# A change to a kernel

A Trainium2 kernel in raw Bass. Each change is traced through the code before it is run; then its result is given, and at the end why.

## The inputs

From the reference program:

~~~python
kernel_name = 'mk_flamingo_gated_d2_seqx_r8_2c9d9b'
~~~

The reference program's inputs, by name, type and shape:

~~~text
x: float32 [2, 512, 128]
ctx_768: float32 [2, 32, 96]
g_xattn: float32 [2]
g_ffn: float32 [2]
L0_xattn_ln1_g: float32 [128]
L0_xattn_ln1_b: float32 [128]
L0_xattn_ln2_g: float32 [96]
L0_xattn_ln2_b: float32 [96]
L0_xattn_Wq: float32 [128, 128]
L0_xattn_bq: float32 [128]
L0_xattn_Wk: float32 [96, 128]
L0_xattn_bk: float32 [128]
L0_xattn_Wv: float32 [96, 128]
L0_xattn_bv: float32 [128]
L0_xattn_Wo: float32 [128, 128]
L0_xattn_bo: float32 [128]
L0_ffn_router_w: float32 [8, 128]
L0_ffn_w1: float32 [8, 128, 128]
L0_ffn_w2: float32 [8, 128, 128]
L1_xattn_Wq: float32 [128, 512]
L1_xattn_Wk: float32 [96, 512]
L1_xattn_Wv: float32 [96, 512]
L1_xattn_Wo: float32 [512, 128]
L1_xattn_bo: float32 [128]
L1_ffn_w_gate: float32 [128, 8]
L1_ffn_b_gate: float32 [8]
L1_ffn_W1: float32 [8, 128, 512]
L1_ffn_b1: float32 [8, 512]
L1_ffn_W2: float32 [8, 512, 128]
L1_ffn_b2: float32 [8, 128]
~~~

## The kernel

This version passes the check below. Parts that the changes do not touch are left out, as marked.

~~~python
import concourse.bass as bass
from concourse import mybir
from contextlib import ExitStack
P = 128
EPS = 1e-05
HALF_RANGE = 2048
ALU = mybir.AluOpType
ACT = mybir.ActivationFunctionType
AX = mybir.AxisListType
F32 = mybir.dt.float32
F16 = mybir.dt.float16
I32 = mybir.dt.int32
U32 = mybir.dt.uint32
EARLY = (("ident", 128), ("ctx", 96), ("ctxT", 64), ("gates", 4), ("vecs", 7), ("mask4", 4), ("mask2", 2),
         ("wk0", 128), ("wv0", 128), ("wq0T", 128), ("wo0", 128), ("bo0", 128), ("bo1", 128))
LATE = (("routerT", 8), ("w_gate", 8), ("b_gate", 8), ("before", 128), ("iota8", 8),
        ("before8", 64), ("thresholds", 64), ("tile_starts", 88), ("row_expert", 1))
def offsets(table):
    at, out = 0, {}
    for name, width in table:
        out[name] = (at, at + width)
        at += width
    return out, at
def gated_blocks_kernel(nc, A, out):
    B, N, D = A["x"].shape
    NC, DC = 32, 96
    K = N // P
    T = B * K
    J = B * NC
    X = 8
    H1, HD = 8, 64
    C1 = H1 * HD // P
    F1 = 512
    M1 = F1 // P
    TS = K + X - 1
    S = TS * P
    GROUPS = ((0, 1), (1, 3), (3, 7), (7, 11))
    NG, GW = len(GROUPS), 4
    assert GROUPS[-1][1] == TS
    BR = 32 + X
    SC0, SC1 = float(D) ** -0.5, float(HD) ** -0.5
    assert S <= HALF_RANGE
    with ExitStack() as ctx:
        def sb(name, shape, dt=F32):
            return ctx.enter_context(nc.sbuf_tensor(name, shape, dt))
        bank = [ctx.enter_context(nc.psum_tensor(f"bank{i}", [P, 512], F32)) for i in range(8)]
# ... lines 47 to 50 left out
        def E(name, rows=P):
            a, b = eo[name]
            return early[0:rows, a:b]
        def Lt(name, rows=P):
            a, b = lo_[name]
            return late[0:rows, a:b]
# ... lines 57 to 59 left out
        zTh = sb("zT_hi", [P, B, N], F16)
        zTl = sb("zT_lo", [P, B, N], F16)
        st = sb("stats", [P, T, 6])
        mv = sb("mean_var", [P, T, 2])
        va = sb("var_eps", [P, T])
        rs = sb("rstd", [P, T])
# ... lines 66 to 94 left out
        pTh = sb("probsT_hi", [P, 2, 512], F16)
        pTl = sb("probsT_lo", [P, 2, 512], F16)
# ... lines 97 to 104 left out
        NW = 4
# ... lines 106 to 109 left out
        b12s = sb("b12_hi_lo", [BR, F1 + D], F16)
        sel = sb("tile_is_expert", [BR, B, TS], F16)
# ... lines 112 to 114 left out
        lg = sb("logits", [P, T, X])
# ... lines 116 to 136 left out
        tex = sb("tile_expert", [BR, TS])
        texi = sb("tile_expert_int", [1, B * TS], I32)
        diag = sb("pos_diag", [P, T, P], F16)
        posr = sb("pos_row", [P, B * N], F16)
        iotas = sb("slot_row", [P, S], F16)
        slotc = sb("slot_col", [P, TS])
        zh = sb("z_hi", [P, T, D], F16)
        zl = sb("z_lo", [P, T, D], F16)
        G = w1[:, :, :].rearrange("p a n -> p (a n)").bitcast(F16)[:, 0:T * S].rearrange("p (k s) -> p k s", k=T)
        zsh, zsl = pTh, pTl
        Q = sb("return_onehot", [P, 2, N], F16)
        yT = sb("returned_T", [P, N])
        yhl = sb("sorted_out", [P, 2, 2, D], F16)
        made = {}
        def s(name):
            if name not in made:
                made[name] = ctx.enter_context(nc.semaphore(name))
            return made[name]
        block = ctx.enter_context(nc.Block())
        def tok(a, b):
            return a[b].rearrange("(p k) d -> p k d", k=K)
        def half(t, b):
            return t[:, b * K:(b + 1) * K]
        def bc(a, shape):
            return a.unsqueeze(len(a.shape)).to_broadcast(shape)
        UW = X * P // 2
        W1S = 16
        w0f, w0hf, w0lf = (t[:, :, :].rearrange("p a n -> p (a n)") for t in (w0, w0h, w0l))
        w1f = w1[:, :, :].rearrange("p a n -> p (a n)")
        W1W = F1
        assert W1S == 2 * X
        def w1_part(i, part):
            return w1s[:, i % X, i // X, part, :]
        def on_pool(g, k):
            return k in ((), (), (2, 3), range(K))[g] if g < NG else g > NG
        def slots(g):
            return GROUPS[g % NG][0] * P, GROUPS[g % NG][1] * P
        GATHER = {0: (2, 0, 2), 1: (2, 2, 4), 3: (3, 0, 2), 4: (3, 2, 4), 8: (4, 0, 4), 9: (5, 0, 4),
                  11: (6, 0, 2), 12: (6, 2, 4), 14: (7, 0, 2), 15: (7, 2, 4)}
        SORTED = {2: 2, 5: 3, 9: 4, 10: 5, 13: 6, 16: 7}
        TILES = B * TS
        def group_end(g):
            return g // NG * TS + GROUPS[g % NG][1]
        group_of = [g for g in range(B * NG) for _ in range(*GROUPS[g % NG])]
        def gather_onehot(eng, g, k):
            a, b = slots(g)
            t = g // NG * K + k
            return eng.tensor_scalar(G[:, t, a:b], iotas[:, a:b], pos[:, t:t + 1], None, ALU.is_equal)
        def onehots_made(pool_side, g, k):
            return sum(on_pool(i, j) == pool_side for i in range(g + 1) for j in range(K) if (i, j) <= (g, k))
        turned_bank = (bank[0], bank[4])
        h1b, y1b = (bank[2], bank[6]), (bank[3], bank[7])
        W1EARLY = 4
        def gated_on_act(u):
            return u % 2 == 0
        def gated_count(u):
            return sum(gated_on_act(i) == gated_on_act(u) for i in range(u + 1))
        score_bank = (bank[6], bank[6], bank[3], bank[2])
        probs_bank = (bank[7], bank[7], bank[4], bank[5])
        out_bank = (bank[0], bank[2], bank[6], bank[7])
        logit_bank = {(1, 0): bank[6], (1, 1): bank[7], (3, 0): bank[0], (3, 1): bank[1]}
        def rank_ps(b):
            return bank[b][:, 128:128 + (K + 1) * X]
        def out1_ps(q):
            return out_bank[q][:, 0:2 * D]
        @block.sync
        def _(sp):
            sp.dma_start(early[:, 0:eo["wk0"][0]], A["early"][:, 0:eo["wk0"][0]]).then_inc(s("early_in"), 16)
            sp.dma_start(half(x, 0), tok(A["x"], 0)).then_inc(s("x_in0"), 16)
# ... lines 206 to 228 left out
        def _(pool):
# ... lines 230 to 236 left out
            def slot_numbers(i):
                w = S // 4
                return pool.iota(iotas[:, i * w:(i + 1) * w], [[1, w]], base=i * w, channel_multiplier=0, allow_small_or_imprecise_dtypes=True)
            def rstd(i, b):
                pool.wait_ge(s("var"), i * B + b + 1)
                pool.tensor_tensor(half(rs, b), half(va, b), half(nhalf, b), ALU.pow).then_inc(s("rstd"), 1)
            def low_part(dst, src, hi, a, n):
                return pool.tensor_tensor(dst[:, a:a + n], src[:, a:a + n], hi[:, a:a + n], ALU.subtract)
            def w1_lo(i):
                pool.wait_ge(s("w1_hi"), i + 1)
                pool.tensor_tensor(w1_part(i, 1), w1f[:, i * W1W:(i + 1) * W1W], w1_part(i, 0), ALU.subtract).then_inc(s("w1_lo"), 1)
            slot_numbers(0)
            rstd(0, 0)
# ... lines 250 to 252 left out
            slot_numbers(3)
            pool.iota(slotc[:, :], [[P, TS]], base=0, channel_multiplier=1, allow_small_or_imprecise_dtypes=True).then_inc(s("iotas"), 1)
            for i in range(4):
                pool.wait_ge(s("w0_hi"), i + 1)
# ... lines 257 to 260 left out
            def collect(u):
                b = u // X
                pool.wait_ge(s("y_gated_act" if gated_on_act(u) else "y_gated_dve"), gated_count(u))
                if u:
                    pool.wait_ge(s("x2"), u)
                pool.tensor_tensor(half(x, b), half(x, b), yg[:, u % 2, :].rearrange("p (k d) -> p k d", k=K), ALU.add).then_inc(s("x2"), 1)
# ... lines 267 to 278 left out
            def z_lo(b):
                pool.wait_ge(s("z_hi"), b + 1)
                pool.tensor_tensor(half(zl, b), half(z, b), half(zh, b), ALU.subtract).then_inc(s("z_lo"), 1)
            def onehots(b):
                pool.wait_ge(s("pos"), b + 1)
                for g in range(b * NG, (b + 1) * NG):
                    for k in range(K):
                        if on_pool(g, k):
                            gather_onehot(pool, g, k).then_inc(s("onehot_pool"), 1)
            z_lo(0)
            rstd(3, 1)
            pool.wait_ge(s("w1_lo"), W1S)
            onehots(0)
            z_lo(1)
            onehots(1)
        @block.scalar
        def _(act):
            a = nc.scalar
            act.wait_ge(s("early_in"), 16)
            a.activation(tg[:, :], E("gates"), ACT.Tanh).then_inc(s("tanh"), 1)
            def zT_hi(i, b):
                act.wait_ge(s("zT_ps"), i * B + b + 1)
                a.copy(zTh[:, b, :], bank[b][:, :]).then_inc(s("zT_hi"), 1)
            def hi(dst, src, **kw):
                return a.activation(dst, src, ACT.Copy, **kw)
            def w0_hi(i):
                if i == 0:
                    act.wait_ge(s("w0_in"), 16)
                a.copy(w0hf[:, i * UW:(i + 1) * UW], w0f[:, i * UW:(i + 1) * UW]).then_inc(s("w0_hi"), 1)
            def w1_hi(i):
                if i % (W1S // 2) == 0:
                    act.wait_ge(s(f"w1_in{i // (W1S // 2)}"), 16)
                a.copy(w1_part(i, 0), w1f[:, i * W1W:(i + 1) * W1W]).then_inc(s("w1_hi"), 1)
            def exp0(b):
                act.wait_ge(s("shift0"), b + 1)
                a.activation(pr[:, b, 0:P], sd[:, b, 0:P], ACT.Exp, scale=SC0).then_inc(s("exp0"), 1)
            def probs0_hi(b):
                act.wait_ge(s("pT0_ps"), b + 1)
                a.copy(pTh[:, b, 0:P], bank[2 + b][:, P:2 * P]).then_inc(s("pT0_hi"), 1)
            def lexp(i, b):
                act.wait_ge(s("lshift"), i * B + b + 1)
                a.activation(half(ex, b), half(ls, b), ACT.Exp).then_inc(s("lexp"), 1)
            zT_hi(0, 0)
            act.wait_ge(s("kq0_ps"), 1)
            a.copy(kq0[:, :], bank[5][:, 0:J]).then_inc(s("kq0"), 1)
            act.wait_ge(s("c0_ps"), 1)
            a.copy(c0h[:, :, :, :], bank[7][0:1, 256:256 + J].rearrange("p (b j) -> p b j", b=B).unsqueeze(2).to_broadcast([1, B, 4, NC])).then_inc(s("c0_hi"), 1)
            zT_hi(0, 1)
            w0_hi(0)
# ... lines 328 to 346 left out
            act.wait_ge(s("kq1_ps"), 1)
            a.copy(kq1h[:, :, :].rearrange("p b (h j) -> p h b j", h=H1), bank[5][:, :].rearrange("p (h b j) -> p h b j", h=H1, b=B)).then_inc(s("kq1_hi"), 1)
            act.wait_ge(s("vo1_ps"), 1)
            a.activation(vo1h[:, :, :, :].rearrange("p b g d -> p (b g d)"), bank[4][:, :], ACT.Copy, scale=tg[:, 1:2]).then_inc(s("vo1_hi"), 1)
# ... lines 351 to 355 left out
            def hidden0(u):
                act.wait_ge(s("h_ps"), u + 1)
                if u >= 2:
                    act.wait_ge(s("y_ps"), u - 1)
                a.activation(hh[:, u % 2, :], bank[2 + u % 2][:, :], ACT.Relu).then_inc(s("h_hi"), 1)
            def gated(u):
                e, b = u % X, u // X
                act.wait_ge(s("y_ps"), u + 1)
                if u >= 2:
                    act.wait_ge(s("x2"), u - 1)
                act.wait_ge(s("gates_made"), b + 1)
                for k in range(K):
                    last = a.activation(yg[:, u % 2, k * D:(k + 1) * D], bank[4 + u % 2][:, k * D:(k + 1) * D], ACT.Copy, scale=gt[:, b * K + k, e:e + 1])
                last.then_inc(s("y_gated_act"), 1)
            def exp1(q):
                act.wait_ge(s("shift1"), q + 1)
                a.activation(pr[:, q % 2, :], sd[:, q % 2, :], ACT.Exp, scale=SC1).then_inc(s("exp1"), 1)
            def probs1_hi(q):
                act.wait_ge(s("pT1_ps"), q + 1)
                if q >= 2:
                    act.wait_ge(s("o1_ps"), q - 1)
                a.copy(pTh[:, q % 2, :], probs_bank[q][:, :]).then_inc(s("pT1_hi"), 1)
            def z_hi(b):
                a.copy(half(zh, b), half(z, b)).then_inc(s("z_hi"), 1)
            hidden0(0)
            for u in range(2 * X):
# ... lines 382 to 398 left out
            w1_hi(9)
            w1_hi(10)
            w1_hi(11)
            zT_hi(2, 1)
            probs1_hi(1)
            w1_hi(12)
            w1_hi(13)
            exp1(2)
            w1_hi(14)
            probs1_hi(2)
            exp1(3)
            zT_hi(3, 0)
            w1_hi(15)
            probs1_hi(3)
            z_hi(0)
            lexp(1, 0)
            def sorted_hi(g):
                a0, b0 = slots(g)
                act.wait_ge(s("gather_ps"), g + 1)
                if g >= 2:
                    act.wait_ge(s("h1_ps"), group_end(g - 2))
                a.copy(zsh[:, g % 2, 0:b0 - a0], bank[4 + g % 2][:, 0:b0 - a0]).then_inc(s("sorted_hi"), 1)
            def pos_row(b):
                act.wait_ge(s("pos_ps"), b + 1)
                a.copy(posr[:, b * N:(b + 1) * N], bank[b][:, :]).then_inc(s("pos_row"), 1)
            def y1_hi(t):
                act.wait_ge(s("y1_ps"), t + 1)
                if t >= 2:
                    act.wait_ge(s("returned"), t - 1)
                a.copy(yhl[:, t % 2, 0, :], y1b[t % 2][:, 0:D]).then_inc(s("y1_hi"), 1)
            def returned_T(b):
                act.wait_ge(s("returned"), (b + 1) * TS)
                a.copy(yT[:, :], bank[b][:, :]).then_inc(s("yT"), 1)
            sorted_hi(0)
            zT_hi(3, 1)
            z_hi(1)
            sorted_hi(1)
            pos_row(0)
            for t in range(TILES):
                act.wait_ge(s("h1_ps"), t + 1)
                if t >= 2:
                    act.wait_ge(s("y1_ps"), t - 1)
                a.activation(hh[:, t % 2, :], h1b[t % 2][:, :], ACT.Relu).then_inc(s("h1_hi"), 1)
                if t in SORTED:
                    sorted_hi(SORTED[t])
                if t:
                    y1_hi(t - 1)
                if t == 3:
                    lexp(1, 1)
                if t == 6:
                    pos_row(1)
                if t == TS + 1:
                    returned_T(0)
            y1_hi(TILES - 1)
            returned_T(1)
        @block.tensor
        def _(pe):
            mm, tr = nc.tensor.matmul, nc.tensor.transpose
            def mm3(out_ap, sh, sl, mh, ml, start=True, stop=True):
                mm(out_ap, sh, mh, start=start, stop=False, skip_group_check=True)
                mm(out_ap, sh, ml, start=False, stop=False, skip_group_check=True)
                return mm(out_ap, sl, mh, start=False, stop=stop, skip_group_check=True)
# ... lines 461 to 465 left out
            mm(bank[7][:, 0:J], E("wk0", DC), c2T[:, :], start=True, stop=True)
            mm(bank[7][:, J:2 * J], E("wv0", DC), c2T[:, :], start=True, stop=True).then_inc(s("kv0_ps"), 1)
            def transpose_z(i, b):
                pe.wait_ge(s("z"), i * B + b + 1)
                for k in range(K):
                    last = tr(bank[b][:, k * P:(k + 1) * P], z[:, b * K + k, :], ident[:, :])
                last.then_inc(s("zT_ps"), 1)
            def scores0(b):
                pe.wait_ge(s("zT_lo"), b + 1)
                pe.wait_ge(s("kq0_lo"), 1)
                for k in range(K):
                    mm3(bank[2 + b][:, k * NC:(k + 1) * NC], zTh[:, b, k * P:(k + 1) * P], zTl[:, b, k * P:(k + 1) * P],
                        kq0h[:, b * NC:(b + 1) * NC], kq0l[:, b * NC:(b + 1) * NC], start=k == 0, stop=False)
                pe.wait_ge(s("c0_lo"), 1)
                mm(bank[2 + b][:, 0:P], ones_row[:, :], c0h[0:1, b], start=False, stop=False, skip_group_check=True)
                mm(bank[2 + b][:, 0:P], ones_row[:, :], c0l[0:1, b], start=False, stop=True, skip_group_check=True).then_inc(s("s0_ps"), 1)
            transpose_z(0, 0)
            pe.wait_ge(s("kv0"), 1)
            mm(bank[5][:, 0:J], E("wq0T"), kT0[:, :], start=True, stop=True).then_inc(s("kq0_ps"), 1)
            pe.wait_ge(s("kq0"), 1)
            vec = E("vecs")
            mm(bank[7][0:1, 256:256 + J], vec[:, 1:2], kq0[:, :], start=True, stop=False)
            mm(bank[7][0:1, 256:256 + J], vec[:, 2:3], kT0[:, :], start=False, stop=True).then_inc(s("c0_ps"), 1)
            scores0(0)
            pe.wait_ge(s("ones"), 1)
# ... lines 491 to 495 left out
            pe.wait_ge(s("attn1_in"), 16)
            def context1(which):
                for c in range(C1):
                    last = mm(bank[4][:, which * 256 + c * J:which * 256 + (c + 1) * J], lay1[0:DC, 1 + which, c * P:(c + 1) * P], E("ctxT", DC), start=True, stop=True)
                return last
            def turn0(b):
                pe.wait_ge(s("p0"), b + 1)
                tr(bank[2 + b][:, P:2 * P], pr[:, b, 0:P], ident[:, :]).then_inc(s("pT0_ps"), 1)
            def mix0(b):
                pe.wait_ge(s("pT0_lo"), b + 1)
                mm3(bank[b][:, :], pTh[:, b, 0:P], pTl[:, b, 0:P], vo0h[:, b], vo0l[:, b]).then_inc(s("o0_ps"), 1)
            context1(0)
            turn0(0)
# ... lines 509 to 525 left out
            last.then_inc(s("vo1_ps"), 1)
            def logits(i, b):
                pe.wait_ge(s("zT_lo"), i * B + b + 1)
                pe.wait_ge(s("router"), 1)
                for k in range(K):
                    at = k * X
                    last = mm3(logit_bank[i, b][:, at:at + X], zTh[:, b, k * P:(k + 1) * P], zTl[:, b, k * P:(k + 1) * P],
                               rth[:, i // 2 * X:(i // 2 + 1) * X], rtl[:, i // 2 * X:(i // 2 + 1) * X])
                last.then_inc(s("lg_ps"), 1)
# ... lines 535 to 539 left out
            def up0(u):
                e, b = u % X, u // X
                if u >= 2:
                    pe.wait_ge(s("h_lo"), u - 1)
                mm3(bank[2 + u % 2][:, :], w0h[:, 0, e * P:(e + 1) * P], w0l[:, 0, e * P:(e + 1) * P], zTh[:, b, :], zTl[:, b, :]).then_inc(s("h_ps"), 1)
            def y_taken(u):
                pe.wait_ge(s("y_gated_act" if gated_on_act(u) else "y_gated_dve"), gated_count(u))
            def down0(u):
                e, b = u % X, u // X
                pe.wait_ge(s("h_lo"), u + 1)
                if u >= 2:
                    y_taken(u - 2)
                for k in range(K):
                    last = mm3(bank[4 + u % 2][:, k * D:(k + 1) * D], hh[:, u % 2, k * P:(k + 1) * P], hl[:, u % 2, k * P:(k + 1) * P],
                               w0h[:, 1, e * P:(e + 1) * P], w0l[:, 1, e * P:(e + 1) * P])
                last.then_inc(s("y_ps"), 1)
            def scores1(q):
                b = q // 2
                if q == 1:
                    pe.wait_ge(s("shift1"), 1)
                if q == 3:
                    pe.wait_ge(s("x3"), 2)
                pe.wait_ge(s("zT_lo"), 2 * B + b + 1)
                for v in range(2):
                    k = (q % 2) * 2 + v
                    last = mm3(score_bank[q][:, v * 256:(v + 1) * 256], zTh[:, b, k * P:(k + 1) * P], zTl[:, b, k * P:(k + 1) * P], kq1h[:, b], kq1l[:, b])
                last.then_inc(s("s1_ps"), 1)
            def turn1(q):
                pe.wait_ge(s("p1"), q + 1)
                if q == 1:
                    pe.wait_ge(s("pT1_lo"), 1)
                for v in range(4):
                    last = tr(probs_bank[q][:, v * P:(v + 1) * P], pr[:, q % 2, v * P:(v + 1) * P], ident[:, :])
                last.then_inc(s("pT1_ps"), 1)
            def mix1(q):
                b = q // 2
                pe.wait_ge(s("pT1_lo"), q + 1)
                for v in range(2):
                    for g in range(2):
                        c = (v * 2 + g) * P
                        last = mm3(out1_ps(q)[:, v * D:(v + 1) * D], pTh[:, q % 2, c:c + P], pTl[:, q % 2, c:c + P],
                                   vo1h[:, b, g, :], vo1l[:, b, g, :], start=g == 0, stop=g == 1)
                last.then_inc(s("o1_ps"), 1)
# ... lines 583 to 596 left out
            turn1(0)
            mix1(0)
            y_taken(2 * X - 2)
            y_taken(2 * X - 1)
            transpose_z(2, 1)
            turn1(1)
            scores1(2)
            mix1(1)
            scores1(3)
            turn1(2)
            transpose_z(3, 0)
            mix1(2)
            logits(3, 0)
            turn1(3)
            mix1(3)
            def ranks(b):
                pe.wait_ge(s("chosen"), b + 1)
                mm(rank_ps(b)[:, 0:K * X], before16[:, :], half(oh16, b), start=True, stop=True, skip_group_check=True)
                for k in range(K):
                    last = mm(rank_ps(b)[:, (k + 1) * X:].rearrange("p (t e) -> p t e", e=X), ones16[:, :],
                              oh16[:, b * K + k, :].unsqueeze(1).to_broadcast([P, K - k, X]), start=False, stop=True, skip_group_check=True)
                last.then_inc(s("rank_ps"), 1)
            def pos_rows(b):
                pe.wait_ge(s("diag"), b + 1)
                for k in range(K):
                    last = mm(bank[b][:, k * P:(k + 1) * P], ones16[:, :], diag[:, b * K + k, :], start=True, stop=True)
                last.then_inc(s("pos_ps"), 1)
            def gather(g, k0, k1):
                a0, b0 = slots(g)
                w = b0 - a0
                pe.wait_ge(s("z_lo"), g // NG + 1)
                if g >= 2 and k0 == 0:
                    pe.wait_ge(s("sorted_lo"), g - 1)
                for k in range(k0, k1):
                    if on_pool(g, k):
                        pe.wait_ge(s("onehot_pool"), onehots_made(True, g, k))
                    else:
                        pe.wait_ge(s("onehot"), onehots_made(False, g, k))
                    t = g // NG * K + k
                    mm(bank[4 + g % 2][:, 0:w], zh[:, t, :], G[:, t, a0:b0], start=k == 0, stop=False)
                    last = mm(bank[4 + g % 2][:, 0:w], zl[:, t, :], G[:, t, a0:b0], start=False, stop=k == K - 1)
                if k1 == K:
                    last.then_inc(s("gather_ps"), 1)
            def up1(t):
                g = group_of[t]
                o = (t % TS - GROUPS[g % NG][0]) * P
                if t % TS == 0:
                    pe.wait_ge(s("tile_select"), t // TS + 1)
                pe.wait_ge(s(f"weights_in{t % NW}"), 16 * (t // NW + 1))
                if t % TS == GROUPS[g % NG][0]:
                    pe.wait_ge(s("sorted_lo"), g + 1)
                for c in range(M1):
                    wh, wl = (wt[:, t % NW, 0, part, c * P:(c + 1) * P] for part in range(2))
                    mm3(h1b[t % 2][:, c * P:(c + 1) * P], wh, wl, zsh[:, g % 2, o:o + P], zsl[:, g % 2, o:o + P], stop=False)
                    last = mm(h1b[t % 2][:, c * P:(c + 1) * P], b12s[:, c * P:(c + 1) * P], sel[:, t // TS, t % TS:t % TS + 1].to_broadcast([BR, P]),
                              start=False, stop=True, skip_group_check=True)
                last.then_inc(s("h1_ps"), 1)
            def down1(t):
                pe.wait_ge(s("h1_lo"), t + 1)
                for c in range(M1):
                    wh, wl = (wt[:, t % NW, 1, part, c * P:(c + 1) * P] for part in range(2))
                    hc, lc = (h[:, t % 2, c * P:(c + 1) * P] for h in (hh, hl))
                    mm(y1b[t % 2][:, 0:D], hc, wh, start=c == 0, stop=False, skip_group_check=True)
                    mm(y1b[t % 2][:, 0:D], lc, wh, start=False, stop=False, skip_group_check=True)
                    mm(y1b[t % 2][:, 0:D], hc, wl, start=False, stop=False, skip_group_check=True)
                mm(y1b[t % 2][:, 0:D], sel[:, t // TS, t % TS:t % TS + 1].to_broadcast([BR, P]), b12s[:, F1:F1 + D],
                   start=False, stop=True, skip_group_check=True).then_inc(s("y1_ps"), 1)
            def give_back(t):
                b = t // TS
                if t % TS == 0:
                    pe.wait_ge(s("pos_row"), b + 1)
                pe.wait_ge(s("y1_lo"), t + 1)
                for part in range(2):
                    last = mm(bank[b][:, :], yhl[:, t % 2, part, :], Q[:, t % 2, :], start=t % TS == 0 and part == 0, stop=t % TS == TS - 1 and part == 1,
                              skip_group_check=True)
                last.then_inc(s("returned"), 1)
            def turn_back(b):
                pe.wait_ge(s("yT"), b + 1)
                for k in range(K):
                    last = tr(turned_bank[b][:, k * D:(k + 1) * D], yT[:, k * P:(k + 1) * P], ident[:, :])
                last.then_inc(s("turned"), 1)
            ranks(0)
            gather(0, 0, K)
            transpose_z(3, 1)
            gather(1, 0, K)
            pos_rows(0)
            up1(0)
            logits(3, 1)
            for t in range(TILES):
                if t + 1 < TILES:
                    up1(t + 1)
                if t in GATHER:
                    gather(*GATHER[t])
                down1(t)
                if t:
                    give_back(t - 1)
                if t == 2:
                    ranks(1)
                if t == 5:
                    pos_rows(1)
                if t == TS + 1:
                    turn_back(0)
            give_back(TILES - 1)
            turn_back(1)
        @block.vector
        def _(dve):
            v = nc.vector
            step = [0]
            def link(ins):
                step[0] += 1
                ins.then_inc(s("dve_step"), 1)
                dve.wait_ge(s("dve_step"), step[0])
            def stats(i, b):
                for k in range(K):
                    last = v.bn_stats(st[:, b * K + k, :], x[:, b * K + k, :])
                link(last)
                for k in range(K):
                    last = v.bn_aggr(mv[:, b * K + k, :], st[:, b * K + k, :])
                link(last)
                if i == 0:
                    v.tensor_scalar(half(va, b), mv[:, b * K:(b + 1) * K, 1], 1.0 + EPS, EPS * EPS, ALU.mult, ALU.add).then_inc(s("var"), 1)
                else:
                    v.tensor_scalar(half(va, b), mv[:, b * K:(b + 1) * K, 1], EPS, None, ALU.add).then_inc(s("var"), 1)
            def apply(i, b):
                dve.wait_ge(s("rstd"), i * B + b + 1)
                for k in range(K):
                    t = b * K + k
                    last = v.tensor_scalar(z[:, t, :], x[:, t, :], mv[:, t, 0:1], rs[:, t:t + 1], ALU.subtract, ALU.mult)
                last.then_inc(s("z"), 1)
            def zT_lo(i, b):
                dve.wait_ge(s("zT_hi"), i * B + b + 1)
                v.tensor_tensor(zTl[:, b, :], bank[b][:, :], zTh[:, b, :], ALU.subtract).then_inc(s("zT_lo"), 1)
            def split(hi, lo, src):
                link(v.tensor_copy(hi, src))
                return v.tensor_tensor(lo, src, hi, ALU.subtract)
            dve.wait_ge(s("early_in"), 16)
            link(v.bn_stats(cst[:, :], E("ctx", J)))
            link(v.bn_aggr(cmv[:, :], cst[:, :]))
            v.tensor_scalar(cva[:, :], cmv[:, 1:2], EPS, None, ALU.add).then_inc(s("cvar"), 1)
            dve.wait_ge(s("crstd"), 1)
            v.tensor_scalar(cz[:, :], E("ctx", J), cmv[:, 0:1], crs[:, 0:1], ALU.subtract, ALU.mult).then_inc(s("cz"), 1)
            dve.wait_ge(s("x_in0"), 16)
            stats(0, 0)
# ... lines 740 to 742 left out
            dve.wait_ge(s("tanh"), 1)
            v.tensor_scalar(mask4g[:, :], E("mask4"), tg[:, 0:1], None, ALU.mult).then_inc(s("mask_gated"), 1)
            apply(0, 0)
            dve.wait_ge(s("kv0_ps"), 1)
            v.tensor_scalar(kT0[:, :], bank[7][:, 0:J], vec[:, 3:4], None, ALU.add)
            v.tensor_scalar(vT0[:, :, :, :], bank[7][:, J:2 * J].rearrange("p (b j) -> p b j", b=B).unsqueeze(2).to_broadcast([P, B, 4, NC]),
                            vec[:, 4:5], None, ALU.add).then_inc(s("kv0"), 1)
            dve.wait_ge(s("x_in1"), 16)
            stats(0, 1)
            dve.wait_ge(s("kq0_ps"), 1)
            dve.wait_ge(s("kq0"), 1)
            link(v.tensor_scalar(kq0h[:, :], bank[5][:, 0:J], vec[:, 0:1], None, ALU.mult))
            v.scalar_tensor_tensor(kq0l[:, :], bank[5][:, 0:J], vec[:, 0:1], kq0h[:, :], ALU.mult, ALU.subtract).then_inc(s("kq0_lo"), 1)
            zT_lo(0, 0)
            dve.wait_ge(s("c0_hi"), 1)
            v.tensor_tensor(c0l[:, :, :, :], bank[7][0:1, 256:256 + J].rearrange("p (b j) -> p b j", b=B).unsqueeze(2).to_broadcast([1, B, 4, NC]),
                            c0h[:, :, :, :], ALU.subtract).then_inc(s("c0_lo"), 1)
            apply(0, 1)
            def softmax_shift(Sc, q, Gr, w, shift):
                sq = sd[:, q, 0:Gr * w].rearrange("p (g w) -> p g w", g=Gr)
                link(v.tensor_reduce(mx[:, q, 0:Gr], Sc, AX.X, ALU.max))
                v.tensor_tensor(sq, Sc, bc(mx[:, q, 0:Gr], [P, Gr, w]), ALU.subtract).then_inc(s(shift), 1)
            def softmax_divide(q, Gr, w, expd, made, count):
                pq = pr[:, q, 0:Gr * w].rearrange("p (g w) -> p g w", g=Gr)
                dve.wait_ge(s(expd), count)
                link(v.tensor_reduce(sm[:, q, 0:Gr], pq, AX.X, ALU.add))
                link(v.reciprocal(ri[:, q, 0:Gr], sm[:, q, 0:Gr]))
                v.tensor_tensor(pq, pq, bc(ri[:, q, 0:Gr], [P, Gr, w]), ALU.mult).then_inc(s(made), 1)
            def shift0(b):
                dve.wait_ge(s("s0_ps"), b + 1)
                softmax_shift(bank[2 + b][:, 0:P].rearrange("p (k j) -> p k j", k=K), b, K, NC, "shift0")
            def probs0_lo(b):
                dve.wait_ge(s("pT0_hi"), b + 1)
                v.tensor_tensor(pTl[:, b, 0:P], bank[2 + b][:, P:2 * P], pTh[:, b, 0:P], ALU.subtract).then_inc(s("pT0_lo"), 1)
            def first_out(b):
                dve.wait_ge(s("o0_ps"), b + 1)
                link(v.tensor_tensor(half(x, b), bank[b][:, :].rearrange("p (k d) -> p k d", k=K), half(x, b), ALU.add))
# ... lines 780 to 796 left out
            v.tensor_copy(before16[:, :], Lt("before"))
# ... lines 798 to 805 left out
            def gate(i, b, kind):
                full = [P, K, X]
                dve.wait_ge(s("lg_ps"), i * B + b + 1)
                ps = logit_bank[2 * i + 1, b][:, 0:K * X].rearrange("p (t e) -> p t e", t=K)
                if i == 0:
                    link(v.tensor_copy(half(lg, b), ps))
                else:
                    link(v.tensor_tensor(half(lg, b), ps, Lt("b_gate").unsqueeze(1).to_broadcast(full), ALU.add))
                for k in range(K):
                    last = v.max(m8[:, b * K + k, :], lg[:, b * K + k, :])
                link(last)
                shift = lambda: v.tensor_tensor(half(ls, b), half(lg, b), bc(m8[:, b * K:(b + 1) * K, 0], full), ALU.subtract).then_inc(s("lshift"), 1)
                if i == 0:
                    shift()
                for k in range(K):
                    last = v.max_index(i8[:, b * K + k, :], m8[:, b * K + k, :], lg[:, b * K + k, :])
                link(last)
                which = Lt("iota8").unsqueeze(1).to_broadcast(full)
                if i == 1:
                    v.tensor_tensor(half(oh16, b), which, bc(i8[:, b * K:(b + 1) * K, 0], full), ALU.is_equal).then_inc(s("chosen"), 1)
                    shift()
                last = v.tensor_tensor(half(oh, b), which, bc(i8[:, b * K:(b + 1) * K, 0], full), ALU.is_equal)
                if i == 0:
                    link(v.tensor_tensor(half(oh2, b), which, bc(i8[:, b * K:(b + 1) * K, 1], full), ALU.is_equal))
                    link(v.tensor_tensor(half(oh, b), half(oh, b), half(oh2, b), ALU.add))
            def gate_values(i, b):
                full = [P, K, X]
                dve.wait_ge(s("lexp"), i * B + b + 1)
                link(v.tensor_reduce(half(zs, b), half(ex, b), AX.X, ALU.add))
                link(v.reciprocal(half(zs, b), half(zs, b)))
                link(v.tensor_scalar(half(zs, b), half(zs, b), tg[:, 2 + i:3 + i], None, ALU.mult))
                if i == 0:
                    link(v.tensor_tensor(half(gt, b), half(ex, b), half(oh, b), ALU.mult))
                    v.tensor_tensor(half(gt, b), half(gt, b), bc(half(zs, b), full), ALU.mult).then_inc(s("gates_made"), 1)
            gate(0, 0, 0)
            def lo0(u):
                dve.wait_ge(s("h_hi"), u + 1)
                v.scalar_tensor_tensor(hl[:, u % 2, :], bank[2 + u % 2][:, :], 0.0, hh[:, u % 2, :], ALU.max, ALU.subtract).then_inc(s("h_lo"), 1)
            def gated(u):
                e, b = u % X, u // X
                dve.wait_ge(s("y_ps"), u + 1)
                dve.wait_ge(s("gates_made"), b + 1)
                if u >= 2:
                    dve.wait_ge(s("x2"), u - 1)
                v.tensor_tensor(yg[:, u % 2, :].rearrange("p (k d) -> p k d", k=K), bank[4 + u % 2][:, :].rearrange("p (k d) -> p k d", k=K),
                                bc(gt[:, b * K:(b + 1) * K, e], [P, K, D]), ALU.mult).then_inc(s("y_gated_dve"), 1)
            def shift1(q):
                dve.wait_ge(s("s1_ps"), q + 1)
                if q >= 2:
                    dve.wait_ge(s("exp1"), q - 1)
                softmax_shift(score_bank[q][:, :].rearrange("p (g j) -> p g j", j=NC), q % 2, 16, NC, "shift1")
            def divide1(q):
                softmax_divide(q % 2, 16, NC, "exp1", "p1", q + 1)
            def probs1_lo(q):
                dve.wait_ge(s("pT1_hi"), q + 1)
                v.tensor_tensor(pTl[:, q % 2, :], probs_bank[q][:, :], pTh[:, q % 2, :], ALU.subtract).then_inc(s("pT1_lo"), 1)
            def out1(q):
                dve.wait_ge(s("o1_ps"), q + 1)
                v.tensor_tensor(x[:, 2 * q:2 * q + 2, :], out1_ps(q).rearrange("p (u d) -> p u d", u=2),
                                x[:, 2 * q:2 * q + 2, :], ALU.add).then_inc(s("x3"), 1)
            lo0(0)
            gate_values(0, 0)
# ... lines 868 to 902 left out
            divide1(1)
            zT_lo(2, 1)
            out1(0)
            probs1_lo(1)
            shift1(2)
            out1(1)
            dve.wait_ge(s("x3"), 2)
            stats(3, 0)
            divide1(2)
            shift1(3)
            apply(3, 0)
            probs1_lo(2)
            divide1(3)
            zT_lo(3, 0)
            out1(2)
            probs1_lo(3)
            gate(1, 0, 1)
            out1(3)
            dve.wait_ge(s("x3"), T // 2)
            stats(3, 1)
            def positions(b):
                dve.wait_ge(s("rank_ps"), b + 1)
                rank = rank_ps(b).rearrange("p (t e) -> p t e", e=X)
                link(v.tensor_tensor(cmp[:, :, :], bc(rank[:, K, :], [P, X, 8]), Lt("thresholds").rearrange("p (e j) -> p e j", e=X), ALU.is_gt))
                link(v.tensor_reduce(ntile[:, b], cmp[:, :, :], AX.X, ALU.add))
                link(v.tensor_tensor(bas8[:, :, :], ntile[:, b].unsqueeze(1).to_broadcast([P, X, X]), Lt("before8").rearrange("p (e j) -> p e j", e=X), ALU.mult))
                link(v.tensor_reduce(base[:, b], bas8[:, :, :], AX.X, ALU.add))
                v.scalar_tensor_tensor(send[:, :], ntile[0:BR, b], float(P), base[0:BR, b], ALU.mult, ALU.add)
                link(v.tensor_tensor(pt8[:, :, :], rank[:, 0:K, :], base[:, b].unsqueeze(1).to_broadcast([P, K, X]), ALU.add))
                v.tensor_tensor(tcmp[:, :, :], send[:, :].unsqueeze(1).to_broadcast([BR, TS, X]), Lt("tile_starts", BR).rearrange("p (t e) -> p t e", t=TS), ALU.is_le)
                link(v.tensor_tensor(pt8[:, :, :], pt8[:, :, :], half(oh, b), ALU.mult))
                v.tensor_reduce(half(pos, b), pt8[:, :, :], AX.X, ALU.add).then_inc(s("pos"), 1)
                v.tensor_reduce(tex[:, :], tcmp[:, :, :], AX.X, ALU.add).then_inc(s("tile_counts"), 1)
                dve.wait_ge(s("pos"), b + 1)
                dve.wait_ge(s("tile_counts"), b + 1)
                v.tensor_scalar(texi[:, b * TS:(b + 1) * TS], tex[0:1, :], float(X - 1), None, ALU.min).then_inc(s("tile_expert"), 1)
                v.tensor_scalar(sel[:, b], tex[:, :], Lt("row_expert", BR), None, ALU.is_equal).then_inc(s("tile_select"), 1)
            def onehots(g):
                for k in range(K):
                    if not on_pool(g, k):
                        gather_onehot(v, g, k).then_inc(s("onehot"), 1)
            def pos_diag(b):
                for k in range(K):
                    last = v.tensor_scalar(diag[:, b * K + k, :], ident16[:, :], pos[:, b * K + k:b * K + k + 1], None, ALU.mult)
                last.then_inc(s("diag"), 1)
            def sorted_lo(g):
                a0, b0 = slots(g)
                dve.wait_ge(s("sorted_hi"), g + 1)
                v.tensor_tensor(zsl[:, g % 2, 0:b0 - a0], bank[4 + g % 2][:, 0:b0 - a0], zsh[:, g % 2, 0:b0 - a0], ALU.subtract).then_inc(s("sorted_lo"), 1)
            def return_onehot(t):
                b = t // TS
                if t >= 2:
                    dve.wait_ge(s("returned"), t - 1)
                v.tensor_scalar(Q[:, t % 2, :], posr[:, b * N:(b + 1) * N], slotc[:, t % TS:t % TS + 1], None, ALU.is_equal).then_inc(s("return_onehot"), 1)
            def y1_lo(t):
                dve.wait_ge(s("y1_hi"), t + 1)
                v.tensor_tensor(yhl[:, t % 2, 1, :], y1b[t % 2][:, 0:D], yhl[:, t % 2, 0, :], ALU.subtract).then_inc(s("y1_lo"), 1)
            def last_out(b):
                dve.wait_ge(s("turned"), b + 1)
                for t in range(b * K, (b + 1) * K):
                    last = v.scalar_tensor_tensor(x[:, t, :], turned_bank[b][:, t % K * D:(t % K + 1) * D], zs[:, t:t + 1], x[:, t, :], ALU.mult, ALU.add)
                last.then_inc(s("x4"), 1)
            positions(0)
            dve.wait_ge(s("iotas"), 1)
            dve.wait_ge(s("w1_lo"), W1S)
            onehots(0)
            apply(3, 1)
            onehots(1)
            pos_diag(0)
            sorted_lo(0)
            zT_lo(3, 1)
            sorted_lo(1)
            onehots(2)
            dve.wait_ge(s("pos_row"), 1)
            for t in range(TILES):
                dve.wait_ge(s("h1_hi"), t + 1)
                v.scalar_tensor_tensor(hl[:, t % 2, :], h1b[t % 2][:, :], 0.0, hh[:, t % 2, :], ALU.max, ALU.subtract).then_inc(s("h1_lo"), 1)
                if t in SORTED:
                    sorted_lo(SORTED[t])
                if t:
                    y1_lo(t - 1)
                return_onehot(t)
                if t == 1:
                    gate(1, 1, 1)
                if t == 3:
                    positions(1)
                if t == 4:
                    pos_diag(1)
                if t == 6:
                    onehots(4)
                    gate_values(1, 0)
                    gate_values(1, 1)
                if t == TS - 1:
                    dve.wait_ge(s("pos_row"), 2)
                if t == TS + 2:
                    last_out(0)
            y1_lo(TILES - 1)
            last_out(1)
_OUT = ((2, 512, 128), "float32")
def kernel(**inputs):
# ... lines 1003 to 1007 left out
    X, M = 8, 4
    def table(columns, parts):
        at, width = offsets(columns)
        out = np.zeros((P, width), np.float32)
        for name, part in parts.items():
            lo, hi = at[name]
            part = np.asarray(part)
            out[0:part.shape[0], lo:hi] = part.reshape(part.shape[0], hi - lo)
        return out
    def rows(v, n=P):
        return np.broadcast_to(v.reshape(1, -1), (n, v.size))
# ... lines 1019 to 1055 left out
    for name, value in sent.items():
        value = np.ascontiguousarray(value)
        arrays[f"in_{name}_dram"] = value
        args[name] = nc.dram_tensor(f"in_{name}_dram", value.shape, mybir.dt.from_np(value.dtype), kind="ExternalInput").ap()
    out = nc.dram_tensor("out_0_dram", _OUT[0], mybir.dt.from_np(np.dtype(_OUT[1])), kind="ExternalOutput").ap()
# ... lines 1061 to 1064 left out
~~~

## The check

Each version is built for the chip and then run in the instruction-level simulator with its race detector on. The run must end, and the outputs must be finite and agree with the reference within bounds. A version can fail by a data race, a semaphore race, a deadlock, NaN or inf, wrong values, a read of memory that it has not written, or a refusal by the build. The simulator fills memory that was never written with NaN and refuses most reads of bytes that still belong to an earlier tile.

## Change 1, to the kernel above

~~~diff
--- before.py
+++ after.py
@@ -143,7 +143,8 @@
         zh = sb("z_hi", [P, T, D], F16)
         zl = sb("z_lo", [P, T, D], F16)
         G = w1[:, :, :].rearrange("p a n -> p (a n)").bitcast(F16)[:, 0:T * S].rearrange("p (k s) -> p k s", k=T)
-        zsh, zsl = pTh, pTl
+        zsh = sb("sorted_hi", [P, 2, GW * P], F16)
+        zsl = sb("sorted_lo", [P, 2, GW * P], F16)
         Q = sb("return_onehot", [P, 2, N], F16)
         yT = sb("returned_T", [P, N])
         yhl = sb("sorted_out", [P, 2, 2, D], F16)
@@ -171,9 +172,9 @@
             return k in ((), (), (2, 3), range(K))[g] if g < NG else g > NG
         def slots(g):
             return GROUPS[g % NG][0] * P, GROUPS[g % NG][1] * P
-        GATHER = {0: (2, 0, 2), 1: (2, 2, 4), 3: (3, 0, 2), 4: (3, 2, 4), 8: (4, 0, 4), 9: (5, 0, 4),
+        GATHER = {0: (2, 0, 2), 1: (2, 2, 4), 3: (3, 0, 2), 4: (3, 2, 4), 9: (4, 0, 4), 10: (5, 0, 4),
                   11: (6, 0, 2), 12: (6, 2, 4), 14: (7, 0, 2), 15: (7, 2, 4)}
-        SORTED = {2: 2, 5: 3, 9: 4, 10: 5, 13: 6, 16: 7}
+        SORTED = {2: 2, 5: 3, 10: 4, 11: 5, 13: 6, 16: 7}
         TILES = B * TS
         def group_end(g):
             return g // NG * TS + GROUPS[g % NG][1]
@@ -185,7 +186,13 @@
         def onehots_made(pool_side, g, k):
             return sum(on_pool(i, j) == pool_side for i in range(g + 1) for j in range(K) if (i, j) <= (g, k))
         turned_bank = (bank[0], bank[4])
-        h1b, y1b = (bank[2], bank[6]), (bank[3], bank[7])
+        h1b = (bank[3], bank[6])
+        def y1_bank(t):
+            return 2 if t >= TS and t % 2 else 7
+        def gather_bank(g):
+            return 5 if g >= NG and g % 2 else 4
+        def last_user(which, i):
+            return next((j for j in range(i - 1, -1, -1) if which(j) == which(i)), None)
         W1EARLY = 4
         def gated_on_act(u):
             return u % 2 == 0
@@ -193,7 +200,7 @@
             return sum(gated_on_act(i) == gated_on_act(u) for i in range(u + 1))
         score_bank = (bank[6], bank[6], bank[3], bank[2])
         probs_bank = (bank[7], bank[7], bank[4], bank[5])
-        out_bank = (bank[0], bank[2], bank[6], bank[7])
+        out_bank = (bank[0], bank[2], bank[6], bank[1])
         logit_bank = {(1, 0): bank[6], (1, 1): bank[7], (3, 0): bank[0], (3, 1): bank[1]}
         def rank_ps(b):
             return bank[b][:, 128:128 + (K + 1) * X]
@@ -405,11 +412,9 @@
             w1_hi(13)
             exp1(2)
             w1_hi(14)
+            w1_hi(15)
+            zT_hi(3, 0)
             probs1_hi(2)
-            exp1(3)
-            zT_hi(3, 0)
-            w1_hi(15)
-            probs1_hi(3)
             z_hi(0)
             lexp(1, 0)
             def sorted_hi(g):
@@ -417,7 +422,7 @@
                 act.wait_ge(s("gather_ps"), g + 1)
                 if g >= 2:
                     act.wait_ge(s("h1_ps"), group_end(g - 2))
-                a.copy(zsh[:, g % 2, 0:b0 - a0], bank[4 + g % 2][:, 0:b0 - a0]).then_inc(s("sorted_hi"), 1)
+                a.copy(zsh[:, g % 2, 0:b0 - a0], bank[gather_bank(g)][:, 0:b0 - a0]).then_inc(s("sorted_hi"), 1)
             def pos_row(b):
                 act.wait_ge(s("pos_ps"), b + 1)
                 a.copy(posr[:, b * N:(b + 1) * N], bank[b][:, :]).then_inc(s("pos_row"), 1)
@@ -425,13 +430,11 @@
                 act.wait_ge(s("y1_ps"), t + 1)
                 if t >= 2:
                     act.wait_ge(s("returned"), t - 1)
-                a.copy(yhl[:, t % 2, 0, :], y1b[t % 2][:, 0:D]).then_inc(s("y1_hi"), 1)
+                a.copy(yhl[:, t % 2, 0, :], bank[y1_bank(t)][:, 0:D]).then_inc(s("y1_hi"), 1)
             def returned_T(b):
                 act.wait_ge(s("returned"), (b + 1) * TS)
                 a.copy(yT[:, :], bank[b][:, :]).then_inc(s("yT"), 1)
             sorted_hi(0)
-            zT_hi(3, 1)
-            z_hi(1)
             sorted_hi(1)
             pos_row(0)
             for t in range(TILES):
@@ -443,9 +446,16 @@
                     sorted_hi(SORTED[t])
                 if t:
                     y1_hi(t - 1)
-                if t == 3:
+                if t == 0:
+                    exp1(3)
+                if t == 2:
+                    probs1_hi(3)
+                if t == 5:
+                    zT_hi(3, 1)
+                    z_hi(1)
+                if t == 7:
                     lexp(1, 1)
-                if t == 6:
+                if t == 9:
                     pos_row(1)
                 if t == TS + 1:
                     returned_T(0)
@@ -603,12 +613,9 @@
             scores1(2)
             mix1(1)
             scores1(3)
+            transpose_z(3, 0)
             turn1(2)
-            transpose_z(3, 0)
-            mix1(2)
             logits(3, 0)
-            turn1(3)
-            mix1(3)
             def ranks(b):
                 pe.wait_ge(s("chosen"), b + 1)
                 mm(rank_ps(b)[:, 0:K * X], before16[:, :], half(oh16, b), start=True, stop=True, skip_group_check=True)
@@ -625,16 +632,16 @@
                 a0, b0 = slots(g)
                 w = b0 - a0
                 pe.wait_ge(s("z_lo"), g // NG + 1)
-                if g >= 2 and k0 == 0:
-                    pe.wait_ge(s("sorted_lo"), g - 1)
+                if last_user(gather_bank, g) is not None and k0 == 0:
+                    pe.wait_ge(s("sorted_lo"), last_user(gather_bank, g) + 1)
                 for k in range(k0, k1):
                     if on_pool(g, k):
                         pe.wait_ge(s("onehot_pool"), onehots_made(True, g, k))
                     else:
                         pe.wait_ge(s("onehot"), onehots_made(False, g, k))
                     t = g // NG * K + k
-                    mm(bank[4 + g % 2][:, 0:w], zh[:, t, :], G[:, t, a0:b0], start=k == 0, stop=False)
-                    last = mm(bank[4 + g % 2][:, 0:w], zl[:, t, :], G[:, t, a0:b0], start=False, stop=k == K - 1)
+                    mm(bank[gather_bank(g)][:, 0:w], zh[:, t, :], G[:, t, a0:b0], start=k == 0, stop=False)
+                    last = mm(bank[gather_bank(g)][:, 0:w], zl[:, t, :], G[:, t, a0:b0], start=False, stop=k == K - 1)
                 if k1 == K:
                     last.then_inc(s("gather_ps"), 1)
             def up1(t):
@@ -642,6 +649,8 @@
                 o = (t % TS - GROUPS[g % NG][0]) * P
                 if t % TS == 0:
                     pe.wait_ge(s("tile_select"), t // TS + 1)
+                if t == 1:
+                    pe.wait_ge(s("x3"), 3)
                 pe.wait_ge(s(f"weights_in{t % NW}"), 16 * (t // NW + 1))
                 if t % TS == GROUPS[g % NG][0]:
                     pe.wait_ge(s("sorted_lo"), g + 1)
@@ -653,13 +662,15 @@
                 last.then_inc(s("h1_ps"), 1)
             def down1(t):
                 pe.wait_ge(s("h1_lo"), t + 1)
+                if last_user(y1_bank, t) is not None:
+                    pe.wait_ge(s("y1_lo"), last_user(y1_bank, t) + 1)
                 for c in range(M1):
                     wh, wl = (wt[:, t % NW, 1, part, c * P:(c + 1) * P] for part in range(2))
                     hc, lc = (h[:, t % 2, c * P:(c + 1) * P] for h in (hh, hl))
-                    mm(y1b[t % 2][:, 0:D], hc, wh, start=c == 0, stop=False, skip_group_check=True)
-                    mm(y1b[t % 2][:, 0:D], lc, wh, start=False, stop=False, skip_group_check=True)
-                    mm(y1b[t % 2][:, 0:D], hc, wl, start=False, stop=False, skip_group_check=True)
-                mm(y1b[t % 2][:, 0:D], sel[:, t // TS, t % TS:t % TS + 1].to_broadcast([BR, P]), b12s[:, F1:F1 + D],
+                    mm(bank[y1_bank(t)][:, 0:D], hc, wh, start=c == 0, stop=False, skip_group_check=True)
+                    mm(bank[y1_bank(t)][:, 0:D], lc, wh, start=False, stop=False, skip_group_check=True)
+                    mm(bank[y1_bank(t)][:, 0:D], hc, wl, start=False, stop=False, skip_group_check=True)
+                mm(bank[y1_bank(t)][:, 0:D], sel[:, t // TS, t % TS:t % TS + 1].to_broadcast([BR, P]), b12s[:, F1:F1 + D],
                    start=False, stop=True, skip_group_check=True).then_inc(s("y1_ps"), 1)
             def give_back(t):
                 b = t // TS
@@ -677,11 +688,10 @@
                 last.then_inc(s("turned"), 1)
             ranks(0)
             gather(0, 0, K)
-            transpose_z(3, 1)
             gather(1, 0, K)
+            mix1(2)
             pos_rows(0)
             up1(0)
-            logits(3, 1)
             for t in range(TILES):
                 if t + 1 < TILES:
                     up1(t + 1)
@@ -690,9 +700,17 @@
                 down1(t)
                 if t:
                     give_back(t - 1)
+                if t == 0:
+                    turn1(3)
                 if t == 2:
+                    mix1(3)
+                if t == 4:
+                    transpose_z(3, 1)
+                if t == 5:
+                    logits(3, 1)
+                if t == 6:
                     ranks(1)
-                if t == 5:
+                if t == 8:
                     pos_rows(1)
                 if t == TS + 1:
                     turn_back(0)
@@ -909,17 +927,11 @@
             dve.wait_ge(s("x3"), 2)
             stats(3, 0)
             divide1(2)
+            apply(3, 0)
             shift1(3)
-            apply(3, 0)
+            zT_lo(3, 0)
             probs1_lo(2)
-            divide1(3)
-            zT_lo(3, 0)
-            out1(2)
-            probs1_lo(3)
             gate(1, 0, 1)
-            out1(3)
-            dve.wait_ge(s("x3"), T // 2)
-            stats(3, 1)
             def positions(b):
                 dve.wait_ge(s("rank_ps"), b + 1)
                 rank = rank_ps(b).rearrange("p (t e) -> p t e", e=X)
@@ -948,7 +960,7 @@
             def sorted_lo(g):
                 a0, b0 = slots(g)
                 dve.wait_ge(s("sorted_hi"), g + 1)
-                v.tensor_tensor(zsl[:, g % 2, 0:b0 - a0], bank[4 + g % 2][:, 0:b0 - a0], zsh[:, g % 2, 0:b0 - a0], ALU.subtract).then_inc(s("sorted_lo"), 1)
+                v.tensor_tensor(zsl[:, g % 2, 0:b0 - a0], bank[gather_bank(g)][:, 0:b0 - a0], zsh[:, g % 2, 0:b0 - a0], ALU.subtract).then_inc(s("sorted_lo"), 1)
             def return_onehot(t):
                 b = t // TS
                 if t >= 2:
@@ -956,7 +968,7 @@
                 v.tensor_scalar(Q[:, t % 2, :], posr[:, b * N:(b + 1) * N], slotc[:, t % TS:t % TS + 1], None, ALU.is_equal).then_inc(s("return_onehot"), 1)
             def y1_lo(t):
                 dve.wait_ge(s("y1_hi"), t + 1)
-                v.tensor_tensor(yhl[:, t % 2, 1, :], y1b[t % 2][:, 0:D], yhl[:, t % 2, 0, :], ALU.subtract).then_inc(s("y1_lo"), 1)
+                v.tensor_tensor(yhl[:, t % 2, 1, :], bank[y1_bank(t)][:, 0:D], yhl[:, t % 2, 0, :], ALU.subtract).then_inc(s("y1_lo"), 1)
             def last_out(b):
                 dve.wait_ge(s("turned"), b + 1)
                 for t in range(b * K, (b + 1) * K):
@@ -966,12 +978,11 @@
             dve.wait_ge(s("iotas"), 1)
             dve.wait_ge(s("w1_lo"), W1S)
             onehots(0)
-            apply(3, 1)
             onehots(1)
             pos_diag(0)
             sorted_lo(0)
-            zT_lo(3, 1)
             sorted_lo(1)
+            out1(2)
             onehots(2)
             dve.wait_ge(s("pos_row"), 1)
             for t in range(TILES):
@@ -982,14 +993,26 @@
                 if t:
                     y1_lo(t - 1)
                 return_onehot(t)
-                if t == 1:
+                if t == 0:
+                    divide1(3)
+                if t == 2:
+                    probs1_lo(3)
+                if t == 3:
+                    out1(3)
+                    dve.wait_ge(s("x3"), T // 2)
+                    stats(3, 1)
+                if t == 4:
+                    apply(3, 1)
+                if t == 5:
+                    zT_lo(3, 1)
+                if t == 6:
                     gate(1, 1, 1)
-                if t == 3:
+                if t == 7:
                     positions(1)
-                if t == 4:
+                if t == 8:
+                    onehots(4)
                     pos_diag(1)
-                if t == 6:
-                    onehots(4)
+                if t == 9:
                     gate_values(1, 0)
                     gate_values(1, 1)
                 if t == TS - 1:
~~~

### Trace

1. Diff, in order.
- `zsh`, `zsl` become own F16 SBUF tensors `[P, 2, GW * P]`, no longer aliases of `pTh`, `pTl`.
- `GATHER` and `SORTED`: groups 4 and 5 move one tile later.
- `h1b` becomes banks 3, 6; `y1_bank(t)` is 7, or 2 for odd t from TS; `gather_bank(g)` is 4, or 5 for odd g from NG; `last_user` is a helper.
- `out_bank[3]` moves from bank 7 to bank 1.
- Activation: `w1_hi(15)`, `zT_hi(3, 0)` come before `probs1_hi(2)`; `exp1(3)`, `probs1_hi(3)`, `zT_hi(3, 1)`, `z_hi(1)` move into the tile loop at t = 0, 2, 5, 5; `lexp(1, 1)` to 7, `pos_row(1)` to 9.
- Tensor: `transpose_z(3, 0)` before `turn1(2)`; `mix1(2)` after `gather(1, 0, K)`; `turn1(3)`, `mix1(3)`, `transpose_z(3, 1)`, `logits(3, 1)`, `ranks(1)`, `pos_rows(1)` at t = 0, 2, 4, 5, 6, 8. `up1(1)` waits for `x3` 3; gather and `down1` wait through `last_user`.
- Vector: `out1(2)` after `sorted_lo(1)`; `divide1(3)`, `probs1_lo(3)`, `out1(3)` with `stats(3, 1)`, `apply(3, 1)`, `zT_lo(3, 1)`, `gate(1, 1, 1)`, `positions(1)` at t = 0, 2, 3, 4, 5, 6, 7; later ones at 8 and 9.
- No hunk touches the Pool block.

2. Constants: N = 512, so K = 4, TS = 11, TILES = 22, NG = 4. Groups cover tiles 0, 1-2, 3-6, 7-10, then the same offset by 11. New SBUF: 2 tensors of 2*512*2 = 2048 bytes, so 4 KiB per partition. The total cannot be formed, since many allocations are left out.

3. Does gather(0) on bank 4 overwrite probabilities of q = 2? `probs_bank[2]` is bank 4, written by `turn1(2)`, read by `probs1_hi(2)` and `probs1_lo(2)`. Gather(0) waits for `z_lo` 1, which needs `z_hi` 1, issued on the FIFO Activation queue after `probs1_hi(2)`. It also waits for `onehot` 1, issued after `probs1_lo(2)` and after the linked steps of `positions(0)`. The reads are finished; closed.

4. Gather(1) reuses bank 4. `last_user(gather_bank, 1)` = 0, so it waits for `sorted_lo` 1. The Vector queue reaches `sorted_lo(0)` after `onehots(0)`, `onehots(1)`, `pos_diag(0)`; `sorted_hi(0)` needs only `gather_ps` 1. No cycle there. For g = 2, 3, 4 the helper gives 1, 2, 3; for g = 5 None; for 6 and 7, 4 and 5.

5. Bank 6: `mix1(2)` writes it and `out1(2)` reads it. `up1(1)` writes it next, behind `pe.wait_ge(s("x3"), 3)`, and `out1(2)` makes the third increment. The Vector engine reaches `out1(2)` after `sorted_lo(1)`, whose gather precedes `mix1(2)` on the Tensor queue. Closed by that wait.

6. Bank 1: `mix1(3)` at t = 2, read by `out1(3)` at t = 3, then `transpose_z(3, 1)` waits for `z` 8, which `apply(3, 1)` gives after `out1(3)`. Ordered, provided the queues get there.

7. `stats(3, 1)` moved, and it feeds `var`. Who waits on `var`? `rstd(i, b)` on Pool: `pool.wait_ge(s("var"), i * B + b + 1)`. For `rstd(3, 1)` the value is 3*2 + 1 + 1 = 8. Each `stats` increments `var` once, and `stats(3, 1)` is the eighth. The printed Pool tail is:
`z_lo(0)`, `rstd(3, 1)`, `pool.wait_ge(s("w1_lo"), W1S)`, `onehots(0)`, `z_lo(1)`, `onehots(1)`.
So Pool, in program order, cannot issue `onehots(0)` until `stats(3, 1)` has run. Before the change `stats(3, 1)` stood ahead of `positions(0)`. Now it stands in the Vector loop under `if t == 3`.

8. Does anything before Vector's t = 3 need Pool's one-hots? `on_pool(2, k)` is true for k in (2, 3), and `on_pool(3, k)` for all k. Groups 0 and 1 have none, so gather(0) and gather(1) proceed. `GATHER[0]` = (2, 0, 2): k = 0, 1 come from Vector's `onehots(2)`; count `onehots_made(False, 2, 1)` = 4 + 4 + 2 = 10, available. `GATHER[1]` = (2, 2, 4): k = 2 takes the branch `pe.wait_ge(s("onehot_pool"), onehots_made(True, g, k))`, value 1. That increment comes only from Pool's `onehots(0)`.

9. Run the queues.
- Tensor t = 0: `up1(1)`, gather(2, 0, 2), `down1(0)`, `turn1(3)`. `turn1(3)` waits for `p1` 4; Vector t = 0 does `divide1(3)` after Activation's `exp1(3)`, which has `shift1` 4 already. Passes.
- Tensor t = 1: `up1(2)` gives `h1_ps` 3; then gather(2, 2, 4) waits for `onehot_pool` 1.
- Vector t = 1 proceeds: `h1_hi` 2, `y1_lo(0)`, `return_onehot(1)`. Vector t = 2: `h1_hi` 3 can arrive only if Activation passes `act.wait_ge(s("y1_ps"), t - 1)` = 1, which `down1(0)` gave. But then `if t in SORTED`: SORTED[2] = 2, so Activation's `sorted_hi(2)` waits for `gather_ps` 3, and Vector's `sorted_lo(2)` waits for `sorted_hi` 3. Gather(2) is incomplete, so both stop at t = 2.
- Vector t = 3, with `stats(3, 1)`, is never reached; `var` stays at 7; Pool stays in `rstd(3, 1)`.

10. Could another path break the cycle? Even without `sorted_lo(2)`, Vector t = 3 needs `h1_hi` 4, hence `h1_ps` 4, hence `up1(3)`, which is issued at Tensor t = 2, behind the blocked gather. `out1(3)` also needs `mix1(3)` at Tensor t = 2. The omitted lines hold earlier norms; a `var` of 8 before this point would need an additional stats pass, which the numbering `i * B + b + 1` leaves no room for. The cycle is Tensor gather(2, 2, 4) → Pool `onehots(0)` → Pool `rstd(3, 1)` → Vector `stats(3, 1)` → Tensor.

11. Is a race met earlier? `down1(0)` takes bank 7 after `probs1_lo(1)`, well before on Vector. `up1(0)` takes bank 3, whose last reader `shift1(2)` precedes `sorted_lo(0)` on Vector, and `up1(0)` waits for `sorted_lo` 1. `turn1(3)` writes bank 5, previously read for `kq1`, long finished. `exp1(3)` writes `pr` slot 1, read by `turn1(1)`, which precedes `pT1_ps` 2, seen by `probs1_hi(1)`. `pos_rows(0)` on bank 0 waits for `diag` 1, after rank and logit reads. Nothing is left open before the stall.

12. Forecast: the wait cycle of steps 7 to 10 is certain on every schedule, because it rests on per-queue program order and on counts. Races found before it: none. The run should stop at Tensor t = 1 with Pool waiting for `var` 8.

Verdict before the run: it deadlocks (chance of passing: 3 in 100).

### Result

The version deadlocked.

~~~text
DeadlockException: Deadlock detected!
simulate(): machine quiescent with 26 timeline(s) still parked — deadlock:
  core 0 I-1602: parked on SemWait { wait: SyncWait { sync_type: semaphore, id: 135, ant_name: Some("onehot_pool"), wait_mode: sem_ge_imm, wait_value: Some(1), wait_reg: None }, receive_overhead_ns: 29 }
  core 0 I-2892: parked on SemWait { wait: SyncWait { sync_type: semaphore, id: 168, ant_name: Some("sorted_hi"), wait_mode: sem_ge_imm, wait_value: Some(3), wait_reg: None }, receive_overhead_ns: 7 }
[cut]
~~~

## Trying a fix

Steps 7 to 10 found it: `onehot_pool` 1 is the Tensor wait in gather(2, 2, 4), `sorted_hi` 3 Vector's in `sorted_lo(2)`; the rest is cut. Pool must issue `onehots(0)` before `rstd(3, 1)`, which must stay before `z_lo(1)`, since `z_hi` 2 descends from it.

~~~diff
--- before.py
+++ after.py
@@ -294,7 +294,7 @@
                             gather_onehot(pool, g, k).then_inc(s("onehot_pool"), 1)
             z_lo(0)
-            rstd(3, 1)
             pool.wait_ge(s("w1_lo"), W1S)
             onehots(0)
+            rstd(3, 1)
             z_lo(1)
             onehots(1)
~~~

`onehots(0)` needs only `pos` 1 and `w1_lo`, so gather(2) and gather(3) get their six Pool one-hots, and Vector reaches `stats(3, 1)`. `rstd(3, 1)` then serves `apply(3, 1)` at t = 4, before `z_lo(1)`. No count changes. The remaining risk is a fault behind the first, above all in the left-out Sync queue, which likely loads second-half weights on the later `tile_expert` 2; printed waits for t = 3 to 21 close, so a pass is likely. Chance of passing: 88 in 100.

The patched version passed the check.

The pass confirms that Pool's order was the fault: the patch cures it with no count, wait or bank changed. The patched version was not run on a chip. It gives up only the early place of `rstd(3, 1)`, now behind Pool's six one-hots of `onehots(0)`. The forecast's remark on the Sync queue was a guess at left-out lines, marked likely; the pass shows only that no fault followed there.

## Why change 1 failed

The deciding rule is that each engine's stream issues in order, so a blocked wait holds everything queued behind it, needed or not. In the starting kernel the Vector queue ran `stats(3, 1)` ahead of `positions(0)`, so `rstd(3, 1)` could finish first. A chip would hang too: the Trainium skill's page on debugging hangs names unsatisfiable semaphore waits as a cause. Not run on a chip.

The trace in hindsight. The forecast was right, and for the right cause. Steps 7 to 9 decided it, and their counts hold.

Step 11's "previously read for `kq1`, long finished" is incomplete: the expert outputs in `bank[4 + u % 2]` use bank 5 later, and `y_taken(2 * X - 1)` closes that.

Step 10's count of `var` rests partly on left-out lines; the hang agrees with it. The pass of the patched version shows that the checker reports none of the races closed in steps 3 to 6 and 11, and that SBUF space suffices.

To carry over. When a producer such as `stats(3, 1)` is moved later on one queue, find the waits for it on every other queue, including those the change does not touch, and check that nothing queued behind such a wait is needed before the producer's new place.
